# A change to a kernel

A Trainium2 kernel in raw Bass. Each change is traced through the code before it is run; then its result is given, and at the end why.

## The inputs

From the reference program:

~~~python
kernel_name = 'mk_gnn_resnorm_d4_gnn_r32_8f9b25'
~~~

The reference program's inputs, by name, type and shape:

~~~text
x: float32 [50000, 128]
src: int32 [25000]
dst: int32 [25000]
edge_attr_16: float32 [25000, 16]
L0_gnn_W_neigh: float32 [256, 128]
L0_gnn_b_neigh: float32 [128]
L1_gnn_W1: float32 [128, 128]
L1_gnn_W2: float32 [128, 128]
L2_gnn_Wl: float32 [512, 128]
L2_gnn_bl: float32 [512]
L2_gnn_Wr: float32 [512, 128]
L2_gnn_br: float32 [512]
L2_gnn_We: float32 [512, 16]
L2_gnn_att: float32 [4, 128]
L2_gnn_conv_bias: float32 [128]
L2_gnn_g1: float32 [128]
L2_gnn_beta1: float32 [128]
L2_gnn_W1: float32 [256, 128]
L2_gnn_b1: float32 [256]
L2_gnn_W2: float32 [128, 256]
L2_gnn_b2: float32 [128]
L2_gnn_g2: float32 [128]
L2_gnn_beta2: float32 [128]
L3_gnn_W1: float32 [128, 128]
L3_gnn_att_src1: float32 [2, 64]
L3_gnn_att_dst1: float32 [2, 64]
L3_gnn_b1: float32 [128]
L3_gnn_Wsk1: float32 [128, 128]
L3_gnn_bsk1: float32 [128]
L3_gnn_W2: float32 [128, 128]
L3_gnn_att_src2: float32 [2, 64]
L3_gnn_att_dst2: float32 [2, 64]
L3_gnn_b2: float32 [128]
L3_gnn_Wsk2: float32 [128, 128]
L3_gnn_bsk2: float32 [128]
~~~

## The kernel

This version passes the check below. Parts that the changes do not touch are left out, as marked.

~~~python
from contextlib import ExitStack
import numpy as np
import concourse.bass as bass
from concourse import mybir
F32, I32, F16, BF16, U16 = mybir.dt.float32, mybir.dt.int32, mybir.dt.float16, mybir.dt.bfloat16, mybir.dt.uint16
ALU, ACT, AX = mybir.AluOpType, mybir.ActivationFunctionType, mybir.AxisListType
P = 128
D = 128
NODES, EDGES = 50000, 25000
GB = 4
BLOCK = P * GB
SLOT = 4
NB = SLOT * -(-NODES // (SLOT * BLOCK))
NPAD = NB * BLOCK
GC, SLOTS = 7, 4
TURN = GC * SLOTS
J = TURN * -(-EDGES // (P * TURN))
EPAD = P * J
TURNS = J // TURN
ROW = D + 4
HEADS, HD = 4, 4 * D
ATT_IN = 16
WD = 2 + ATT_IN
WS = 2
LOW = 256
HIGH = NPAD // LOW
BIG = 1.0e30
GCN_BETA = (float(np.log(np.float32(1.5))), float(np.log(np.float32(1.25))))
# ... lines 29 to 40 stand in the diff
assert NPAD % LOW == 0 and HIGH <= LOW and J % TURN == 0
assert NPAD % TILE == 0 and TILES % TILE_TURN == 0 and EPAD % TILE == 0 and EQ <= P and J == 2 * EQ and STEPS <= 512
class Phase:
    def __init__(self, nc, name, freed=""):
        self.nc, self.name, self.stack, self.sems = nc, name, ExitStack(), []
# ... lines 46 to 50 left out
    def sb(self, name, shape, dt=F32):
        return self.stack.enter_context(self.nc.sbuf_tensor(f"{self.name}_{name}", shape, dt))
    def ps(self, name, shape, dt=F32):
        return self.stack.enter_context(self.nc.psum_tensor(f"{self.name}_{name}", shape, dt))
# ... lines 55 to 67 left out
def slot_sems(ph, name, slots=SLOT):
    sems = Slots(ph.sem(f"{name}{s}") for s in range(slots))
    if name in ph.freed_names:
        sems.base = 1
        ph.freed.append(sems)
    return sems
def done(engine, sems, turn, s, per_turn=1):
    engine.wait_ge(sems[s], (turn + 1) * per_turn + sems.base)
def free(engine, sems, turn, s, per_turn=1):
    assert sems.base == 1
    engine.wait_ge(sems[s], turn * per_turn + 1)
def bank_free(engine, sems, turn, s, per_turn=1, banks=1):
# ... lines 80 to 89 left out
def constants(nc, keep, stack):
    def sb(name, shape, dt=F32):
        return stack.enter_context(nc.sbuf_tensor(name, shape, dt))
    keep.ident, keep.ones = sb("ident", [P, P]), sb("ones", [P, P])
    keep.ident_h, keep.ones_h = sb("ident_h", [P, P], F16), sb("ones_h", [P, P], F16)
    keep.tri_h, keep.iota_h = sb("tri_h", [P, P], F16), sb("iota_h", [P, LOW], F16)
    keep.ones_b, keep.ident_b = sb("ones_b", [P, P], BF16), sb("ident_b", [P, P], BF16)
    keep.eps, keep.minus_half, keep.minus_one = (sb(n, [P, GB]) for n in ("eps", "minus_half", "minus_one"))
    keep.node_of, keep.from_one, keep.chunk_no = sb("node_of", [P, TILE]), sb("from_one", [P, STEPS]), sb("chunk_no", [P, 2])
    with Phase(nc, "const") as ph:
        node_i, from_one_i, chunk_i = ph.sb("node_i", [P, TILE], I32), ph.sb("from_one_i", [P, STEPS], I32), ph.sb("chunk_i", [P, 2], I32)
        iota_i, filled, iota_done = ph.sb("iota_i", [P, LOW], I32), ph.sem("filled"), ph.sem("iota_done")
        shaped = ph.sem("shaped")
        with nc.Block() as block:
            @block.gpsimd
            def _(pool):
                pool.memset(keep.ident[:, :], 0.0).then_inc(filled, 1)
                pool.memset(keep.ones[:, :], 1.0).then_inc(filled, 1)
                pool.memset(keep.ones_h[:, :], 1.0).then_inc(filled, 1)
                pool.iota(iota_i[:, :], [[1, LOW]], base=0, channel_multiplier=0).then_inc(iota_done, 1)
                pool.iota(node_i[:, :], [[1, 2], [2, P]], base=0, channel_multiplier=0).then_inc(iota_done, 1)
                pool.iota(from_one_i[:, :], [[1, STEPS]], base=1, channel_multiplier=0).then_inc(iota_done, 1)
# ... lines 112 to 131 left out
def sort_pass(nc, keep, name, words, digits, high, load, target):
    with Phase(nc, name, freed="written") as ph:
# ... lines 134 to 159 left out
        scattered, written = slot_sems(ph, "scattered", SLOTS), slot_sems(ph, "written", SLOTS)
# ... lines 161 to 260 left out
def load_edges(nc, src, dst, attr):
    def load(block, ph, pay, loaded):
        ends = ph.sb("ends", [P, 2, J], I32)
        ends_in = ph.sem("ends_in")
        n = 16 if attr is not None else 0
        @block.sync
        def _(sp):
            keys = (dst, src) if attr is not None else (src, dst)
            for i, a in enumerate(keys):
                sp.dma_start(ends[:, i, :], a.rearrange("(p j) -> p j", p=P)).then_inc(ends_in, 16)
            if attr is not None:
                sp.dma_start(pay[:, :, 2:2 + ATT_IN], attr.rearrange("(p j) a -> p j a", p=P)).then_inc(loaded, 16)
        @block.gpsimd
        def _(pool):
            pool.wait_ge(ends_in, 32)
            pool.tensor_copy(pay[:, :, 0], ends[:, 0, :]).then_inc(loaded, 1)
            pool.tensor_copy(pay[:, :, 1], ends[:, 1, :]).then_inc(loaded, 1)
        return n + 2
    return load
def load_sorted(rows):
    def load(block, ph, pay, loaded):
        @block.sync
        def _(sp):
            sp.dma_start(pay[:, :, :], rows.rearrange("(p j) w -> p j w", p=P)).then_inc(loaded, 16)
        return 16
    return load
# ... lines 287 to 295 left out
def edge_tables(nc, keep, name, rows, words, stack, full):
    e = Edges()
    def sb(n, shape, dt=F32):
        return stack.enter_context(nc.sbuf_tensor(f"{name}_{n}", shape, dt))
# ... lines 300 to 315 left out
    with Phase(nc, name + "t") as ph:
        pay, key = ph.sb("pay", [P, J, words]), ph.sb("key", [P, J])
        after, before = ph.sb("after", [P, 1]), ph.sb("before", [P, 1])
# ... lines 319 to 326 left out
        with nc.Block() as block, nc.allow_non_contiguous_dma(reason="one word of an edge's payload"):
# ... lines 328 to 385 left out
            def _(pe):
                pe.wait_ge(diag_ready, 2)
                pe.matmul(spread[:, :, :], keep.ones[:, :], diag[:, :, :], start=True, stop=True).then_inc(spread_done, 1)
# ... lines 389 to 427 left out
class Places:
# ... lines 429 to 434 left out
    def wait(self, place):
        self.engine.wait_ge(self.sem, self.first + place)
def edge_sum(nc, keep, name, e, agg, prepare, table=None, fetched=0):
    out_width = agg.shape[1]
    with Phase(nc, name, freed="written") as ph:
# ... lines 440 to 445 left out
        gathered = slot_sems(ph, "gathered", SLOTS)
        scattered, written = slot_sems(ph, "scattered", SLOTS), slot_sems(ph, "written", SLOTS)
        step, summed = ph.sem("step"), ph.sem("summed")
        carried, fix_in, fix_done, fix_out = ph.sem("carried"), ph.sem("fix_in"), ph.sem("fix_done"), ph.sem("fix_out")
        with nc.Block() as block:
# ... lines 451 to 509 left out
            def _(dve):
# ... lines 511 to 514 left out
                with dve.Fori(0, TURNS) as turn:
                    count = Places(dve, step, turn * per_turn)
                    for s in range(SLOTS):
# ... lines 518 to 521 left out
                        def add_before(k, ready):
                            before = msg[:, s, k - 1, 0:D] if k else msg[:, (s - 1) % SLOTS, GC - 1, 0:D]
                            count.wait(max(ready, add_before.last))
# ... lines 525 to 529 left out
                        count.wait(count.n)
# ... lines 531 to 540 left out
def walk_tables(nc, keep, name, rows, words, stack):
    e = Edges()
    def sb(n, shape, dt=F32):
        return stack.enter_context(nc.sbuf_tensor(f"{name}_{n}", shape, dt))
    e.other_i, e.krel = sb("other_i", [P, J], I32), sb("krel", [P, STEPS])
    e.table, e.close = sb("table", [1, BATCHES, WORDS], U16), sb("close", [1, TILES], U16)
    with Phase(nc, name + "w") as ph:
# ... lines 548 to 551 left out
        begun, opened = ph.sb("begun", [EQ, 2, STEPS], BF16), ph.sb("opened", [EQ, 2, TILES], BF16)
        chosen, tile_off = ph.sb("chosen", [EQ, 2, STEPS], BF16), ph.sb("tile_off", [P, STEPS])
        chunk_i, tile_i = ph.sb("chunk_i", [1, BATCHES, STEPB], I32), ph.sb("tile_i", [1, BATCHES, STEPB], I32)
        bank_i, four_i = ph.sb("bank_i", [1, BATCHES, STEPB], I32), ph.sb("four_i", [1, BATCHES, STEPB], I32)
        begun_ps, opened_ps = ph.ps("begun_ps", [P, 512]), ph.ps("opened_ps", [P, 512])
        high_ps, low_ps, other_ps = ph.ps("high_ps", [P, 512]), ph.ps("low_ps", [P, 512]), ph.ps("other_ps", [P, 2, TILE])
        loaded, chain, marked, counted = ph.sem("loaded"), ph.sem("chain"), ph.sem("marked"), ph.sem("counted")
        picked, keyed, turned = ph.sem("picked"), ph.sem("keyed"), ph.sem("turned")
        with nc.Block() as block:
# ... lines 561 to 568 left out
            def _(dve):
# ... lines 570 to 572 left out
                link(dve.tensor_scalar(high_i[:, :], key_i[:, :], LOW.bit_length() - 1, None, ALU.logical_shift_right))
# ... lines 574 to 577 left out
                for h in range(2):
                    dve.tensor_scalar(begun[:, h, :], keep.from_one[0:EQ, :], starts[:, h:h + 1], None, ALU.is_ge)\
                        .then_inc(marked, 1)
                for h in range(2):
                    dve.tensor_scalar(opened[:, h, :], keep.from_one[0:EQ, 0:TILES], seen[:, h:h + 1], None, ALU.is_ge)\
                        .then_inc(marked, 1)
                link(dve.tensor_scalar(low_i[:, :], key_i[:, :], LOW - 1, None, ALU.bitwise_and))
                dve.tensor_copy(high[:, :], high_i[:, :]).then_inc(marked, 1)
                dve.tensor_copy(low[:, :], low_i[:, :]).then_inc(marked, 1)
                dve.wait_ge(counted, 1)
                for h in range(2):
                    dve.tensor_scalar(chosen[:, h, :], begun_ps[0:EQ, 0:STEPS], keep.chunk_no[0:EQ, h:h + 1], None, ALU.is_equal)\
                        .then_inc(picked, 1)
                link(dve.tensor_tensor(tile_off[:, :], begun_ps[:, 0:STEPS], keep.from_one[:, :], ALU.subtract))
                flat = [a[:, :, :].rearrange("o b k -> o (b k)") for a in (chunk_i, tile_i)]
                link(dve.tensor_scalar(flat[0], begun_ps[0:1, 0:STEPS], -1.0, None, ALU.add))
                link(dve.tensor_scalar(flat[1], tile_off[0:1, :], -1.0, None, ALU.mult))
# ... lines 595 to 603 stand in the diff
                link(dve.tensor_tensor(tile_off[:, :], tile_off[:, :], high_ps[:, 0:STEPS], ALU.add))
                link(dve.scalar_tensor_tensor(e.krel[:, :], tile_off[:, :], float(TILE), low_ps[:, 0:STEPS], ALU.mult, ALU.add))
            @block.tensor
            def _(pe):
# ... lines 608 to 612 left out
                for h in range(2):
                    pe.matmul(begun_ps[:, 0:STEPS], keep.ones_b[0:EQ, :], begun[:, h, :], start=h == 0, stop=h == 1)
                for h in range(2):
                    ins = pe.matmul(opened_ps[:, 0:TILES], keep.ones_b[0:EQ, :], opened[:, h, :], start=h == 0, stop=h == 1)
                ins.then_inc(counted, 1)
                pe.wait_ge(picked, 2)
                for of, to in ((high, high_ps), (low, low_ps)):
                    for h in range(2):
                        ins = pe.matmul(to[:, 0:STEPS], of[:, h * P:(h + 1) * P], chosen[:, h, :], start=h == 0, stop=h == 1)
# ... lines 622 to 625 left out
def walk(nc, keep, name, e, rows, table, summed, out, start):
    width, fetched = out.shape[1], table.shape[1]
    with Phase(nc, name) as ph:
        hot = ph.sb("hot", [P, HOTS, STEPB, TILE])
        ev = ph.sb("ev", [P, EV, 2, width])
        bank = ph.ps("bank", [P, RING * 512])
        got = [ph.sem(f"got{n}") for n in range(7)]
        ready, hot_ready, steps_done = ph.sem("ready"), ph.sem("hot_ready"), ph.sem("steps_done")
        begun, taken, cleared = ph.sem("begun"), ph.sem("taken"), ph.sem("cleared")
        stored = [ph.sem(f"stored{k}") for k in range(EV)]
        start.memory(ph)
        with nc.Block() as block:
            @block.gpsimd
            def _(pool):
                def landed(g):
                    pool.wait_ge(got[g % 7], 64 * (g // 7 + 1))
                    pool.sem_inc(ready, 1)
                for g in range(J // 4):
                    for c in range(4 * g, 4 * g + 4):
                        pool.indirect_dma_start(out=rows[:, c, 0:fetched], out_offset=None, in_=table,
# ... lines 646 to 652 left out
            def _(dve):
                start.prepare(dve, rows)
                with dve.Fori(0, BATCHES // HOTS) as turn:
                    for s in range(HOTS):
                        dve.wait_ge(steps_done, turn * (HOTS * STEPB) + (s + 1) * STEPB)
                        for k in range(STEPB):
                            ins = dve.tensor_scalar(hot[:, s, k, :], keep.node_of[:, :],
                                                    e.krel[:, bass.ds(turn * (HOTS * STEPB) + s * STEPB + k, 1)], None, ALU.is_equal)
                        ins.then_inc(hot_ready, 1)
            @block.tensor
            def _(pe):
                for k in range(RING):
# ... lines 665 to 667 left out
                flat = e.table[:, :, :].rearrange("o b w -> o (b w)")
                with pe.Fori(0, BATCHES // HOTS) as turn:
                    for s in range(HOTS):
                        why = "walk_tables counts steps, chunks and tiles"
                        _, word = nc.values_load_multi_w_load_instructions(
# ... lines 673 to 682 stand in the diff
                                ins = pe.matmul(bank[:, bass.ds(to * 512 + h * width, summed)], hot[:, s, k, h * P:(h + 1) * P],
                                                rows[:, bass.ds(chunk, 1), 0:summed], start=False, stop=False, skip_group_check=True)
                            ins.then_inc(steps_done, 1)
            @block.scalar
            def _(act):
                def tile_bank(k):
                    return bank[:, k % RING * 512:k % RING * 512 + 2 * width].rearrange("p (h d) -> p h d", h=2)
                for k in range(EV):
                    act.sem_inc(stored[k], 16)
                act.sem_inc(taken, 1)
                act.wait_ge(cleared, 1)
                for k in range(RING - 1):
                    start.begin(act, 0, k, tile_bank(k), False).then_inc(begun, 1)
                act.sem_inc(steps_done, HOTS * STEPB)
                def tiles(turn, last):
                    for k in range(TILE_TURN):
                        if k % 4 == 0:
                            _, v = nc.values_load_multi_w_load_instructions(
                                e.close[0:1, bass.ds(turn * TILE_TURN + k, 4)], engines=[mybir.EngineType.Activation], min_val=0,
                                max_val=STEPS + HOTS * STEPB, skip_runtime_bounds_check_because="walk_tables counts steps")
                        act.wait_ge(stored[k % EV], turn * (16 * TILE_TURN // EV) + 16 * (k // EV + 1))
# ... lines 704 to 706 left out
                        start.begin(act, turn, k + RING - 1, tile_bank(k + RING - 1), last).then_inc(begun, 1)
                with act.Fori(0, TILES // TILE_TURN - 1) as turn:
                    tiles(turn, False)
                tiles(TILES // TILE_TURN - 1, True)
            @block.sync
            def _(sp):
                for k in range(FED):
                    start.load(sp, 0, k)
                def tiles(turn, last):
                    for k in range(TILE_TURN):
                        sp.wait_ge(taken, turn * TILE_TURN + k + 2)
                        sp.dma_start(tile_rows(out, turn, k), ev[:, k % EV, :, :]).then_inc(stored[k % EV], 16)
# ... lines 719 to 723 left out
                for k in range(EV):
                    sp.wait_ge(stored[k], 16 * (TILES // EV + 1))
# ... lines 726 to 769 left out
class PrepareAttention:
# ... lines 771 to 775 left out
    def __call__(self, dve, turn, s, msg, count, add_before):
        cols = bass.ds(turn * TURN + s * GC, GC)
        ready = count(dve.tensor_tensor(
# ... lines 779 to 784 left out
class PrepareGatv2:
    steps = (HEADS - 1) * GC
    def __init__(self, keep, xt, wl, bl_parts, alpha):
        self.keep, self.xt, self.wl, self.bl_parts, self.alpha = keep, xt, wl, bl_parts, alpha
    def start(self, block, ph, msg, cleared, written):
# ... lines 790 to 815 left out
        def _(pe):
            def product(turn, c):
# ... lines 818 to 825 left out
    def __call__(self, dve, turn, s, msg, count, add_before):
        ready = [0] * GC
        def head(k, h):
            c = s * GC + k
            part, weight = self.xl_ps[k][:, h * D:(h + 1) * D], self.alpha[:, h, bass.ds(turn * TURN + c, 1)]
            if h == 1:
                dve.wait_ge(self.first_head, turn * TURN + c + 1)
            else:
                count.wait(ready[k])
            ready[k] = count(dve.scalar_tensor_tensor(msg[:, s, k, 0:D], part, weight, msg[:, s, k, 0:D],
                                                      ALU.mult, ALU.add))
        for k in range(0, GC, 2):
# ... lines 838 to 843 left out
            count.wait(ready[pair[-1]])
# ... lines 845 to 852 left out
class Steps:
    def __init__(self, engine, sem, turn, per_turn):
        self.engine, self.sem, self.first, self.per_turn, self.n = engine, sem, turn * per_turn, per_turn, 0
    def __call__(self, ins):
        ins.then_inc(self.sem, 1)
        self.n += 1
    def wait(self):
        self.engine.wait_ge(self.sem, self.first + self.n)
# ... lines 861 to 863 left out
def norm_sums(dve, aside, r, stats, mv, done):
# ... lines 865 to 867 left out
    aside.wait()
# ... lines 869 to 874 left out
def norm_scale(pool, keep, st, mv, rstd, done):
    st(pool.tensor_tensor(rstd, mv[:, :, 1], keep.eps[:, :], ALU.add))
    st.wait()
    pool.tensor_tensor(rstd, rstd, keep.minus_half[:, :], ALU.pow).then_inc(done, 1)
def norm_shift(pool, keep, st, mv, rstd, shift, done):
    st(pool.tensor_tensor(rstd, mv[:, :, 1], keep.eps[:, :], ALU.add))
    st.wait()
    st(pool.tensor_tensor(rstd, rstd, keep.minus_half[:, :], ALU.pow))
    st.wait()
    st(pool.tensor_tensor(shift, mv[:, :, 0], rstd, ALU.mult))
    st.wait()
# ... lines 886 to 898 left out
def pipeline(engine, *stages, per_turn=SLOT, total=NB):
    first = max(lag for lag, _ in stages) // per_turn + 1
    def steps(turn, peeled):
        for s in range(per_turn):
            for lag, fn in stages:
                if not peeled or 0 <= turn * per_turn + s - lag < total:
                    fn(turn + (s - lag) // per_turn, (s - lag) % per_turn)
    for turn in range(first):
        steps(turn, True)
    with engine.Fori(first, total // per_turn) as turn:
        steps(turn, False)
    for turn in range(total // per_turn, total // per_turn + first):
        steps(turn, True)
def node_sage(nc, keep, x, agg, w, bias, y1):
    with Phase(nc, "n0", freed="turned added stored y_ready x1_ready sums_ready meaned inverted") as ph:
        wa, wb, b, b_rest = ph.sb("wa", [P, D]), ph.sb("wb", [P, D]), ph.sb("b", [1, D]), ph.sb("b_rest", [1, D])
        bias_part, bias_parts = [ph.sb(f"bias_part{i}", [1, D], BF16) for i in range(3)], ph.sb("bias_parts", [3, GB, D], BF16)
# ... lines 916 to 922 stand in the diff
        stats, mv, rstd = ph.sb("stats", [P, SLOT, GB, 6]), ph.sb("mv", [P, SLOT, GB, 2]), ph.sb("rstd", [P, SLOT, GB])
        xt_ps = [ph.ps(f"xt_ps{q}", [P, GB, P]) for q in range(BANKS)]
        at_ps = [ph.ps(f"at_ps{q}", [P, GB, P]) for q in range(BANKS)]
        y_ps = [ph.ps(f"y_ps{s}", [P, GB, D]) for s in range(SLOT)]
        w_ready = ph.sem("w_ready")
        chain, parts_split, parts_in = ph.sem("chain"), ph.sem("parts_split"), ph.sem("parts_in")
        weights, added = ph.sem("weights"), slot_sems(ph, "added")
        x_in, ag_in = slot_sems(ph, "x_in"), slot_sems(ph, "ag_in")
        stored = slot_sems(ph, "stored")
        turned, moved, y_ready, x1_ready, steps = (
            slot_sems(ph, "turned"), slot_sems(ph, "moved"), slot_sems(ph, "y_ready"), slot_sems(ph, "x1_ready"), ph.sem("steps"))
        sums_ready, rstd_ready, cleared, norm_step = (
            slot_sems(ph, "sums_ready"), slot_sems(ph, "rstd_ready"), ph.sem("cleared"), ph.sem("norm_step"))
        with nc.Block() as block:
# ... lines 937 to 948 left out
                        sp.wait_ge(turned[s], used)
                        sp.dma_start(xs[:, s], block_rows(x, turn, s)).then_inc(x_in[s], 16)
                        sp.dma_start(ag[:, s], block_rows(agg, turn, s)).then_inc(ag_in[s], 16)
            @block.gpsimd
# ... lines 953 to 959 stand in the diff
                    free(pool, added, turn, s)
                    pool.tensor_tensor(q[:, s, 0, :], ag[:, s, :, D], keep.ones[:, 0:GB], ALU.add).then_inc(counted[s], 1)
# ... lines 962 to 971 stand in the diff
                    st(pool.tensor_tensor(rstd[:, s, :], mv[:, s, :, 1], keep.minus_half[:, :], ALU.pow))
                    st.wait()
# ... lines 974 to 980 stand in the diff
                pe.wait_ge(parts_in, 16 * 3 * GB)
                def turn_over(turn, s):
                    done(pe, x_in, turn, s, 16)
                    done(pe, meaned, turn, s)
# ... lines 985 to 990 left out
                def product(turn, s):
                    done(pe, moved, turn, s, 2)
                    free(pe, x1_ready, turn, s)
                    pe.matmul(y_ps[s][:, :, :], keep.ones_b[0:3, :], bias_parts[:, :, :], start=True, stop=False, skip_group_check=True)
                    for g in range(GB):
                        pe.matmul(y_ps[s][:, g, :], xt[:, s, g, :], wa[:, :], start=False, stop=False, skip_group_check=True)
# ... lines 997 to 1003 stand in the diff
                act.wait_ge(cleared, 2)
                def apply(turn, s):
                    done(act, rstd_ready, turn, s)
                    free(act, stored, turn, s, 16)
                    done(act, meaned, turn, s)
                    act.activation(o[:, s, :, D], rq[:, s, 0, :], ACT.Copy).then_inc(inverted[s], 1)
                    norm_act(act, y_ps[s], rstd[:, s], shift[:, s], o[:, s]).then_inc(x1_ready[s], 1)
                def store(turn, s):
                    done(act, x1_ready, turn, s)
                    done(act, added, turn, s)
                    act.dma_start(block_rows(y1, turn, s), o[:, s]).then_inc(stored[s], 16)
                def move(turn, s):
                    done(act, turned, turn, s)
# ... lines 1017 to 1023 stand in the diff
            def _(dve):
                dve.memset(ninths[:, :], 2.0 / 9.0).then_inc(cleared, 1)
                dve.memset(o[:, :, :, :], 0.0).then_inc(cleared, 1)
                dve.wait_ge(cleared, 2)
# ... lines 1028 to 1033 left out
                def sums(turn, s):
                    st = Steps(dve, steps, turn * SLOT + s, NORM_STEPS + GB)
# ... lines 1036 to 1039 left out
                    st.wait()
# ... lines 1041 to 1044 left out
                    st.wait()
                    dve.scalar_tensor_tensor(mv[:, s, :, 1], mv[:, s, :, 1], LN_EPS, q[:, s, 0, :], ALU.add, ALU.mult).then_inc(sums_ready[s], 1)
                def mean(turn, s):
                    st = Steps(dve, mean_steps, turn * SLOT + s, 2)
                    done(dve, ag_in, turn, s, 16)
                    st(dve.tensor_scalar(q[:, s, 1, :], ag[:, s, :, D], 1.0, None, ALU.max))
                    st.wait()
                    done(dve, counted, turn, s)
                    free(dve, inverted, turn, s)
                    st(dve.reciprocal(rq[:, s], q[:, s]))
# ... lines 1055 to 1061 stand in the diff
        near = ph.sb("near", [P, D])
        ys, ag = ph.sb("ys", [P, SLOT, GB, ROW]), ph.sb("ag", [P, SLOT, GB, D])
        t, xp, xt = ph.sb("t", [P, SLOT, GB, D]), ph.sb("xp", [P, SLOT, GB, D]), ph.sb("xt", [P, SLOT, GB, P])
        o, r = ph.sb("o", [P, SLOT, GB, D]), ph.sb("r", [P, SLOT, GB, D])
# ... lines 1066 to 1070 left out
        y_in, ag_in, stored = slot_sems(ph, "y_in"), slot_sems(ph, "ag_in"), slot_sems(ph, "stored")
        own_ready, xp_ready, turned, moved, y_ready, out_ready = (
            slot_sems(ph, n) for n in ("own_ready", "xp_ready", "turned", "moved", "y_ready", "out_ready"))
        sums_ready, rstd_ready, pool_step, steps = slot_sems(ph, "sums_ready"), slot_sems(ph, "rstd_ready"), ph.sem("pool_step"), ph.sem("steps")
        with nc.Block() as block:
# ... lines 1076 to 1087 left out
            def _(pool):
                def deviation(turn, s):
                    st = Steps(pool, pool_step, turn * SLOT + s, 2)
                    done(pool, sums_ready, turn, s)
                    st(pool.tensor_tensor(rstd[:, s, :], mv[:, s, :, 1], keep.minus_half[:, :], ALU.pow))
                    st.wait()
                    st(pool.tensor_tensor(shift[:, s, :], mv[:, s, :, 0], rstd[:, s, :], ALU.mult))
                    st.wait()
                    pool.tensor_tensor(shift[:, s, :], shift[:, s, :], keep.minus_one[:, :], ALU.mult).then_inc(rstd_ready[s], 1)
                pipeline(pool, (4, deviation))
            @block.tensor
            def _(pe):
# ... lines 1100 to 1104 left out
                def turn_over(turn, s):
# ... lines 1106 to 1110 left out
                def product(turn, s):
# ... lines 1112 to 1118 left out
            def _(act):
# ... lines 1120 to 1124 left out
                def apply(turn, s):
# ... lines 1126 to 1128 left out
                def move(turn, s):
# ... lines 1130 to 1132 left out
                def store(turn, s):
                    done(act, out_ready, turn, s)
                    act.dma_start(block_rows(x2, turn, s), o[:, s]).then_inc(stored[s], 16)
# ... lines 1136 to 1139 left out
            def _(dve):
# ... lines 1141 to 1159 left out
                def sums(turn, s):
# ... lines 1161 to 1164 left out
                    st.wait()
# ... lines 1166 to 1168 left out
                    st.wait()
# ... lines 1170 to 1173 left out
                    st.wait()
# ... lines 1175 to 1183 left out
ATT_PARTS = ((0, 0), (0, 1), (0, 2), (1, 0), (1, 1), (2, 0))
PARTS_IN = len(ATT_PARTS) * ATT_IN + 3
def gatv2_weights(nc, keep, stack, w):
    g = Keep()
    def sb(name, shape, dt=F32):
        return stack.enter_context(nc.sbuf_tensor(f"gat2_{name}", shape, dt))
    g.wl, g.wr, g.att = sb("wl", [P, HD]), sb("wr", [P, HD]), sb("att", [P, HD])
    g.edge, g.bl_parts = sb("edge", [PARTS_IN, HD], BF16), sb("bl_parts", [3, HD], BF16)
    with Phase(nc, "g2w") as ph:
        both = ph.sb("both", [1, 3, HD])
        part, bias_part = ([ph.sb(f"{n}{i}", [1, HD], BF16) for i in range(3)] for n in ("part", "bias_part"))
# ... lines 1195 to 1198 left out
        with nc.Block() as block:
            @block.sync
            def _(sp):
# ... lines 1202 to 1210 left out
                for i in range(3):
                    row = len(ATT_PARTS) * ATT_IN + i
                    sp.dma_start(g.edge[row:row + 1, :], bias_part[i][0:1, :]).then_inc(spread, 16)
                    sp.dma_start(g.bl_parts[i:i + 1, :], part[i][0:1, :]).then_inc(spread, 16)
# ... lines 1215 to 1226 left out
def gatv2_logits(nc, keep, e, g, x, xt, logits):
    with Phase(nc, "lg", freed="turned") as ph:
# ... lines 1229 to 1237 left out
        sums = ph.sb("sums", [P, 2, HEADS, GC])
# ... lines 1239 to 1241 left out
        gathered = slot_sems(ph, "gathered", SLOTS)
        turned = slot_sems(ph, "turned", SLOTS)
# ... lines 1244 to 1246 left out
        with nc.Block() as block:
# ... lines 1248 to 1265 left out
            def _(pe):
                def turn_over(turn, c):
# ... lines 1268 to 1276 left out
                def product(turn, c):
# ... lines 1278 to 1286 left out
            def _(act):
                ph.free_slots(act)
                def move(turn, c):
# ... lines 1290 to 1300 left out
            def _(dve):
                ones = len(ATT_PARTS) * ATT_IN
                dve.memset(parts[:, :, :, ones:PARTS_IN], 1.0).then_inc(parts_ready, 1)
                def split(turn, c):
# ... lines 1305 to 1310 left out
                    def part(first, count):
                        return parts[:, q, :, first * ATT_IN:(first + count) * ATT_IN].rearrange("p k (n a) -> p k n a", n=count)
                    st(dve.tensor_copy(part(0, 3), att.unsqueeze(2).broadcast_to([P, GC, 3, ATT_IN])))
                    st.wait()
                    st(dve.tensor_tensor(rest[:, q], att, parts[:, q, :, 0:ATT_IN], ALU.subtract))
                    st.wait()
                    st(dve.tensor_copy(part(3, 2), rest[:, q].unsqueeze(2).broadcast_to([P, GC, 2, ATT_IN])))
                    st.wait()
                    st(dve.tensor_tensor(rest[:, q], rest[:, q], parts[:, q, :, 3 * ATT_IN:4 * ATT_IN], ALU.subtract))
                    st.wait()
                    dve.tensor_copy(parts[:, q, :, 5 * ATT_IN:6 * ATT_IN], rest[:, q]).then_inc(parts_ready, 1)
                def move(turn, c):
# ... lines 1323 to 1329 left out
                def score(turn, c):
# ... lines 1331 to 1334 left out
                    for h in range(HEADS):
                        part = slice(h * D, (h + 1) * D)
# ... lines 1337 to 1339 left out
                    if k == GC - 1:
                        dve.wait_ge(scored, turn * TURN + c + 1)
                        dve.tensor_copy(logits[:, :, bass.ds(turn * TURN + s * GC, GC)], sums[:, s % 2]).then_inc(grouped, 1)
                pipeline(dve, (0, split), (4, move), (5, leaky), (6, score), per_turn=TURN, total=J)
SLOPE = 0.2
def softmax(nc, keep, e, heads, logits, out, name, make_logits=None, top=None, total=None):
    with Phase(nc, name) as ph:
        mem = reduce_memory(ph, heads)
        red = ph.sb("red", [P, heads, J])
        chain, ready, done = ph.sem("chain"), ph.sem("ready"), ph.sem("done")
        top = top if top is not None else red[:, :, :]
        with nc.Block() as block:
            @block.vector
            def _(dve):
# ... lines 1354 to 1358 left out
                dve.sem_inc(ready, 1)
                dve.wait_ge(done, 1)
                sums = total if total is not None else red[:, :, :]
# ... lines 1362 to 1367 left out
            def _(act):
                act.wait_ge(ready, 1)
# ... lines 1370 to 1374 left out
def gatv2_edges(nc, keep, e, w, x, agg):
    with ExitStack() as stack:
# ... lines 1377 to 1379 left out
        alpha = stack.enter_context(nc.sbuf_tensor("alpha", [P, HEADS, J], F32))
# ... lines 1381 to 1383 left out
def gat_edges(nc, keep, name, e, h, agg):
    with ExitStack() as stack:
        def sb(n, shape):
            return stack.enter_context(nc.sbuf_tensor(f"{name}_{n}", shape, F32))
# ... lines 1388 to 1391 left out
        with Phase(nc, name + "g", freed="kept") as ph:
# ... lines 1393 to 1395 left out
            gathered, kept = slot_sems(ph, "gathered", SLOTS), slot_sems(ph, "kept", SLOTS)
# ... lines 1397 to 1443 left out
def node_gatv2(nc, keep, x2, agg, w, gat, x3, h3):
    with Phase(nc, "n2", freed="f_ready h_out h_ready y_ready turned3 x3_out turned1 x3_ready scaled2 sums1") as ph:
# ... lines 1446 to 1462 left out
        x_in, ag_in, x3_out, h_out = (slot_sems(ph, n) for n in ("x_in", "ag_in", "x3_out", "h_out"))
        x_added = slot_sems(ph, "x_added")
        scaled2a = ph.sem("scaled2a")
        added, sums1, rstd1, normed1, scaled1 = (slot_sems(ph, n) for n in ("added", "sums1", "rstd1", "normed1", "scaled1"))
        turned1, moved1, f_ready, gelued, y_ready = (slot_sems(ph, n) for n in ("turned1", "moved1", "f_ready", "gelued", "y_ready"))
        sums2, rstd2, scaled2 = (slot_sems(ph, n) for n in ("sums2", "rstd2", "scaled2"))
        sums3, rstd3, x3_ready = (slot_sems(ph, n) for n in ("sums3", "rstd3", "x3_ready"))
        turned3, moved3, h_ready, h_kept = (slot_sems(ph, n) for n in ("turned3", "moved3", "h_ready", "h_kept"))
# ... lines 1471 to 1473 left out
        with nc.Block() as block, nc.allow_non_contiguous_dma(reason="the FFN's first bias, a column for each half"):
# ... lines 1475 to 1498 left out
            def _(pool):
                pool.wait_ge(w_ready, 1)
                def add(turn, s):
                    done(pool, x_in, turn, s, 16)
                    free(pool, turned1, turn, s)
                    pool.tensor_tensor(r1[:, s], xs[:, s], wide(vec["conv_bias"][:, :]), ALU.add).then_inc(added[s], 1)
# ... lines 1505 to 1507 left out
                def deviation(i, sums, out):
# ... lines 1509 to 1520 left out
            def _(dve):
# ... lines 1522 to 1533 left out
                def wait(sem, turn, s):
                    dve.wait_ge(sem, turn * SLOT + s + 1)
# ... lines 1536 to 1543 left out
                def statistics(i, r):
                    def fn(turn, s):
                        if i == 2:
                            done(dve, scaled2, turn, s)
                        else:
                            wait(summed[i], turn, s)
# ... lines 1550 to 1553 left out
                def together(i, out):
                    def fn(turn, s):
                        wait(taken[i], turn, s)
# ... lines 1557 to 1571 left out
                def second_residual(turn, s):
                    done(dve, rstd2, turn, s)
                    done(dve, x_added, turn, s)
                    wait(scaled2a, turn, s)
# ... lines 1576 to 1664 left out
class Attend:
    FIRST_STEPS, LAST_STEPS = 6, 3
    def __init__(self, ph, hs, ag):
# ... lines 1668 to 1674 left out
        self.h_in, self.ag_in = slot_sems(ph, "h_in"), slot_sems(ph, "ag_in")
        self.less_ready, self.exps_ready, self.share_ready = (slot_sems(ph, n) for n in ("less_ready", "exps_ready", "share_ready"))
        self.u_ready = slot_sems(ph, "u_ready")
# ... lines 1678 to 1681 left out
    def first(self, dve, turn, s):
        a, h = self, GAT_HEADS
        st = Steps(dve, a.steps[0], turn * SLOT + s, a.FIRST_STEPS)
# ... lines 1685 to 1689 left out
        st.wait()
        st(dve.scalar_tensor_tensor(a.own[:, s], a.own[:, s], SLOPE, a.own[:, s], ALU.mult, ALU.max))
        st(dve.tensor_tensor(a.top[:, s], a.top[:, s], a.ag[:, s, :, D:D + h], ALU.add))
        st.wait()
        st(dve.tensor_tensor(a.most[:, s], a.top[:, s], a.own[:, s], ALU.max))
        st.wait()
# ... lines 1696 to 1701 left out
    def last(self, dve, turn, s):
        a = self
        st = Steps(dve, a.steps[1], turn * SLOT + s, a.LAST_STEPS)
        done(dve, a.exps_ready, turn, s)
        st(dve.tensor_tensor(a.total[:, s], a.ag[:, s, :, D + GAT_HEADS:ROW], a.exps[:, s, 0], ALU.mult))
        st.wait()
        st(dve.scalar_tensor_tensor(a.total[:, s], a.total[:, s], 1e-16, a.exps[:, s, 1], ALU.add, ALU.add))
        st.wait()
        free(dve, a.u_ready, turn, s)
        st(dve.reciprocal(a.total[:, s], a.total[:, s]))
        st.wait()
# ... lines 1713 to 1721 left out
def node_gat(nc, keep, x3, h3, agg, one, two, s2, h2):
    with Phase(nc, "n3", freed="h_out product_ready r_ready share_ready exps_ready u_ready s_out turned added") as ph:
# ... lines 1724 to 1732 left out
        x_in, added, turned, moved, r_ready, relued = (slot_sems(ph, n) for n in ("x_in", "added", "turned", "moved", "r_ready", "relued"))
        weighed = slot_sems(ph, "weighed")
        product_ready, s_ready, h_kept, s_out, h_out = (slot_sems(ph, n) for n in ("product_ready", "s_ready", "h_kept", "s_out", "h_out"))
        n_weights = 16 * 9
        with nc.Block() as block, nc.allow_non_contiguous_dma(reason="two biases, a float on each partition"):
            @block.sync
            def _(sp):
# ... lines 1740 to 1746 left out
                with sp.Fori(0, NTURN) as turn:
                    used = sp.snap(turn + 1)
                    for s in range(SLOT):
                        sp.wait_ge(turned[s], used)
                        sp.wait_ge(added[s], used)
# ... lines 1752 to 1754 left out
            def _(pool):
                pool.wait_ge(w_ready, 1)
                def add(turn, s):
                    done(pool, x_in, turn, s, 16)
                    free(pool, s_out, turn, s, 16)
                    pool.tensor_tensor(xb[:, s], xs[:, s], wide(bias2[:, :]), ALU.add).then_inc(added[s], 1)
# ... lines 1761 to 1783 left out
            def _(pe):
                pe.wait_ge(w_ready, 1)
                def turn_over(turn, s):
# ... lines 1787 to 1800 left out
                def product(turn, s):
# ... lines 1802 to 1811 left out
            def _(act):
                ph.free_slots(act)
                act.wait_ge(w_ready, 1)
                def store(turn, s):
                    done(act, s_ready, turn, s)
                    act.dma_start(block_rows(s2, turn, s), xb[:, s]).then_inc(s_out[s], 16)
# ... lines 1818 to 1824 left out
                def move(turn, s):
# ... lines 1826 to 1836 left out
def node_last(nc, keep, s2, h2, agg, out):
    with Phase(nc, "n4", freed="weighed stored share_ready exps_ready u_ready out_ready sums_ready") as ph:
# ... lines 1839 to 1842 left out
        s_in, sums_ready, rstd_ready, out_ready, stored = (slot_sems(ph, n) for n in ("s_in", "sums_ready", "rstd_ready", "out_ready", "stored"))
        shift, own_steps, weighed = ph.sb("shift", [P, SLOT, GB]), ph.sem("own_steps"), slot_sems(ph, "weighed")
        dve_steps, pool_steps = ph.sem("dve_steps"), ph.sem("pool_steps")
        with nc.Block() as block:
            @block.sync
            def _(sp):
                with sp.Fori(0, NTURN) as turn:
                    used = sp.snap(turn + 1)
                    for s in range(SLOT):
                        sp.wait_ge(weighed[s], used)
                        a.load(sp, turn, s, used, h2, agg)
                        sp.dma_start(ss[:, s], block_rows(s2, turn, s)).then_inc(s_in[s], 16)
            @block.gpsimd
            def _(pool):
                def deviation(turn, s):
# ... lines 1858 to 1860 left out
                def own(turn, s):
# ... lines 1862 to 1864 left out
                    st.wait()
# ... lines 1866 to 1869 left out
            def _(dve):
                def sums(turn, s):
# ... lines 1872 to 1876 left out
                    st.wait()
# ... lines 1878 to 1884 left out
            def _(act):
                ph.free_slots(act)
                def store(turn, s):
                    done(act, out_ready, turn, s)
                    act.dma_start(block_rows(out, turn, s), os[:, s]).then_inc(stored[s], 16)
                def apply(turn, s):
# ... lines 1891 to 1896 left out
def find_descents(nc, keep, dst, descents):
    with Phase(nc, "fd") as ph:
# ... lines 1899 to 1901 left out
        loaded, chain, counted, summed, preset = (ph.sem(n) for n in ("loaded", "chain", "counted", "summed", "preset"))
        view = dst.rearrange("(p j) -> p j", p=P)
        with nc.Block() as block, nc.allow_non_contiguous_dma(reason="the first edge of each partition"):
# ... lines 1905 to 1910 left out
            def _(dve):
# ... lines 1912 to 1916 left out
                dve.tensor_reduce(count[:, :], flags[:, :], AX.X, ALU.add).then_inc(counted, 1)
# ... lines 1918 to 1920 left out
            def _(pe):
                pe.wait_ge(counted, 1)
                pe.matmul(total_ps[:, :], keep.ones[:, :], count[:, :], start=True, stop=True).then_inc(summed, 1)
def lay_out_sorted(nc, src, dst, attr, target):
    with Phase(nc, "lo") as ph:
        pay = ph.sb("pay", [P, J, WD])
        loaded, stored = ph.sem("loaded"), ph.sem("stored")
        with nc.Block() as block:
            n_loads = load_edges(nc, src, dst, attr)(block, ph, pay, loaded)
            @block.scalar
            def _(act):
                act.wait_ge(loaded, n_loads)
                act.dma_start(target.rearrange("(p j) w -> p j w", p=P), pay[:, :, :]).then_inc(stored, 16)
                act.wait_ge(stored, 16)
# ... lines 1935 to 1941 stand in the diff
    with ExitStack() as stack:
        keep = Keep()
        constants(nc, keep, stack)
        descents = stack.enter_context(nc.sbuf_tensor("descents", [P, 1], I32))
        find_descents(nc, keep, dst, descents)
        unsorted = nc.values_load(descents[0:1, 0:1], min_val=0, max_val=EPAD)
        with nc.If(unsorted > 0):
            sort_pass(nc, keep, "d1", WD, LOW, False, load_edges(nc, src, dst, attr), by_dst[0])
# ... lines 1950 to 1960 stand in the diff
            with nc.sbuf_tensor("y_rows", [P, J, ROW], F32) as rows:
                walk(nc, keep, "e1a", on_src, rows, y1, D, m1, FromRows(y1))
                walk(nc, keep, "e1b", on_src, rows, m1, D, z2, FromScaledRows(m1))
            node_gcn(nc, keep, y1, z2, (gcn["W1"], gcn["W2"]), GCN_BETA, x2)
        to_dst = edge_tables(nc, keep, "e", by_dst[1], WD, stack, True)
# ... lines 1966 to 1971 left out
def kernel(**inputs):
# ... lines 1973 to 1987 left out
    src, dst = (take(n, padded(inputs[n], EPAD, NPAD - 1)) for n in ("src", "dst"))
    attr = take("edge_attr_16", padded(inputs["edge_attr_16"], EPAD, 0))
# ... lines 1990 to 1996 left out
    gnn(nc, x, src, dst, attr, {"W": sage["W_neigh"], "b": sage["b_neigh"]}, gcn, gat2, gat, out)
    r = run_bass_kernel_spmd(nc, [arrays], core_ids=[0])
    return r.results[0]["out"][:NODES]
~~~

## The check

Each version is built for the chip and then run in the instruction-level simulator with its race detector on. The run must end, and the outputs must be finite and agree with the reference within bounds. A version can fail by a data race, a semaphore race, a deadlock, NaN or inf, wrong values, a read of memory that it has not written, or a refusal by the build. The simulator fills memory that was never written with NaN and refuses most reads of bytes that still belong to an earlier tile. The race detector takes semaphore waits and drains, with what follows from them, as order. Queue order serves between TensorE's matmuls and transposes, except in the row-tile case below; on another engine it does not order a compute instruction's write after an earlier compute instruction's read, whatever the distance. It also counts as data races, when nothing orders them, two engines on one PSUM bank and 32-partition quadrant, reads included; two matmuls from different row tiles of one tiling mode into one bank and quadrant; and two Pool instructions in which different Q7 cores both read or both write the same 16 partitions, the cores being counted from each operand's start partition. A wait on an engine's compute instruction covers its earlier compute instructions. Most reads of SBUF or PSUM bytes last written under another tensor's name are refused, padding included.

## Change 1, to the kernel above

~~~diff
--- before.py
+++ after.py
@@ -29,12 +29,11 @@
 FAR = 65536.0
 TILE = 2 * P
 TILES = NPAD // TILE
-STEPB = 11
-HALF = 6
-WORDS = STEPB + 4
-STEPS = -(-(TILES + J - 1) // (2 * STEPB)) * 2 * STEPB
+RING, HOTS = 8, 3
+STEPB = 6
+WORDS = STEPB + 2
+STEPS = -(-(TILES + J - 1) // (HOTS * STEPB)) * HOTS * STEPB
 BATCHES = STEPS // STEPB
-RING, HOTS = 8, 2
 EQ = EPAD // TILE
 EV, FED = 4, 10
 TILE_TURN = 40
@@ -595,9 +594,8 @@
                 link(dve.tensor_scalar(bank_i[:, :, :], tile_i[:, :, :], RING - 1, 8, ALU.bitwise_and, ALU.logical_shift_left))
                 link(dve.tensor_scalar(four_i[:, :, :], chunk_i[:, :, :], 2, None, ALU.logical_shift_right))
                 dve.tensor_tensor(e.table[:, :, 0:STEPB], chunk_i[:, :, :], bank_i[:, :, :], ALU.add)
-                for n, k in enumerate((HALF - 1, STEPB - 1)):
-                    dve.tensor_scalar(e.table[:, :, STEPB + 2 * n], four_i[:, :, k], 1.0, None, ALU.add)
-                    dve.tensor_scalar(e.table[:, :, STEPB + 2 * n + 1], tile_i[:, :, k], 1.0, None, ALU.add)
+                dve.tensor_scalar(e.table[:, :, STEPB], four_i[:, :, STEPB - 1], 1.0, None, ALU.add)
+                dve.tensor_scalar(e.table[:, :, STEPB + 1], tile_i[:, :, STEPB - 1], 1.0, None, ALU.add)
                 dve.scalar_tensor_tensor(e.close[:, :], opened_ps[0:1, 0:TILES], float(HOTS * STEPB - 1),
                                          keep.from_one[0:1, 0:TILES], ALU.add, ALU.add)
                 dve.wait_ge(keyed, 1)
@@ -673,10 +671,9 @@
                             flat[0:1, bass.ds(turn * (HOTS * WORDS) + s * WORDS, WORDS)], engines=[mybir.EngineType.PE],
                             min_val=0, max_val=RING << 8, skip_runtime_bounds_check_because=why)
                         pe.wait_ge(hot_ready, turn * HOTS + s + 1)
+                        pe.wait_ge(ready, word[STEPB])
+                        pe.wait_ge(begun, word[STEPB + 1])
                         for k in range(STEPB):
-                            if k % HALF == 0:
-                                pe.wait_ge(ready, word[STEPB + k // HALF * 2])
-                                pe.wait_ge(begun, word[STEPB + k // HALF * 2 + 1])
                             chunk = nc.s_assert_within(word[k] & 255, 0, J - 1, skip_runtime_bounds_check_because=why)
                             to = nc.s_assert_within(word[k] >> 8, 0, RING - 1, skip_runtime_bounds_check_because=why)
                             for h in range(2):
@@ -916,7 +913,7 @@
         xs, ag = ph.sb("xs", [P, SLOT, GB, D]), ph.sb("ag", [P, SLOT, GB, ROW])
         shift, q, part = ph.sb("shift", [P, SLOT, GB]), ph.sb("q", [P, SLOT, 2, GB]), ph.sb("part", [P, SLOT, GB])
         rq, ninths = ph.sb("rq", [P, SLOT, 2, GB]), ph.sb("ninths", [P, GB])
-        counted, meaned, inverted = slot_sems(ph, "counted"), slot_sems(ph, "meaned"), slot_sems(ph, "inverted")
+        counted, mixed, meaned, inverted = (slot_sems(ph, n) for n in ("counted", "mixed", "meaned", "inverted"))
         mean_steps, pool_step = ph.sem("mean_steps"), ph.sem("pool_step")
         o = ph.sb("o", [P, SLOT, GB, ROW])
         xt, at = ph.sb("xt", [P, SLOT, GB, P]), ph.sb("at", [P, SLOT, GB, P])
@@ -953,7 +950,7 @@
             def _(pool):
                 pool.wait_ge(cleared, 2)
                 def degree(turn, s):
-                    st = Steps(pool, pool_step, turn * SLOT + s, 2)
+                    st = Steps(pool, pool_step, turn * SLOT + s, 1)
                     done(pool, ag_in, turn, s, 16)
                     free(pool, sums_ready, turn, s)
                     free(pool, meaned, turn, s)
@@ -962,10 +959,7 @@
                     done(pool, counted, turn, s)
                     st(pool.tensor_tensor(part[:, s, :], q[:, s, 0, :], ninths[:, :], ALU.mult))
                     st.wait()
-                    st(pool.tensor_tensor(part[:, s, :], part[:, s, :], keep.ones[:, 0:GB], ALU.add))
-                    st.wait()
-                    free(pool, stored, turn, s, 16)
-                    pool.tensor_tensor(o[:, s, :, D + 1], part[:, s, :], q[:, s, 0, :], ALU.mult).then_inc(added[s], 1)
+                    pool.tensor_tensor(part[:, s, :], part[:, s, :], keep.ones[:, 0:GB], ALU.add).then_inc(mixed[s], 1)
                 def deviation(turn, s):
                     st = Steps(pool, norm_step, turn * SLOT + s, 2)
                     done(pool, sums_ready, turn, s)
@@ -974,7 +968,11 @@
                     st(pool.tensor_tensor(shift[:, s, :], mv[:, s, :, 0], rstd[:, s, :], ALU.mult))
                     st.wait()
                     pool.tensor_tensor(shift[:, s, :], shift[:, s, :], keep.minus_one[:, :], ALU.mult).then_inc(rstd_ready[s], 1)
-                pipeline(pool, (0, degree), (3, deviation))
+                def factor(turn, s):
+                    done(pool, mixed, turn, s)
+                    free(pool, stored, turn, s, 16)
+                    pool.tensor_tensor(o[:, s, :, D + 1], part[:, s, :], q[:, s, 0, :], ALU.mult).then_inc(added[s], 1)
+                pipeline(pool, (0, degree), (3, deviation), (3, factor))
             @block.tensor
             def _(pe):
                 pe.wait_ge(w_ready, 1)
@@ -997,7 +995,7 @@
                         ins = pe.matmul(y_ps[s][:, g, :], at[:, s, g, :], wb[:, :], start=False, stop=g == GB - 1,
                                         skip_group_check=True)
                     ins.then_inc(y_ready[s], 1)
-                pipeline(pe, (2, product), (0, turn_over))
+                pipeline(pe, (2, product), (1, turn_over))
             @block.scalar
             def _(act):
                 ph.free_slots(act)
@@ -1017,7 +1015,7 @@
                     free(act, y_ready, turn, s)
                     act.activation(xt[:, s], xt_ps[s % BANKS][:, :, :], ACT.Copy).then_inc(moved[s], 1)
                     act.activation(at[:, s], at_ps[s % BANKS][:, :, :], ACT.Copy).then_inc(moved[s], 1)
-                pipeline(act, (3, apply), (0, move), (3, store))
+                pipeline(act, (4, apply), (1, move), (4, store))
                 for s in range(SLOT):
                     done(act, stored, NTURN - 1, s, 16)
             @block.vector
@@ -1055,7 +1053,7 @@
                     st.wait()
                     dve.tensor_tensor(ag[:, s, :, 0:D], ag[:, s, :, 0:D], rq[:, s, 1, :].unsqueeze(2).broadcast_to([P, GB, D]),
                                       ALU.mult).then_inc(meaned[s], 1)
-                pipeline(dve, (2, sums), (0, mean))
+                pipeline(dve, (0, mean), (3, sums))
 def node_gcn(nc, keep, y1, agg, w, beta, x2):
     with Phase(nc, "n1", freed="xp_ready turned y_ready sums_ready stored out_ready") as ph:
         w1, w2, wm, mix_t = ph.sb("w1", [P, D]), ph.sb("w2", [P, D]), ph.sb("wm", [P, D]), ph.sb("mix_t", [P, D])
@@ -1935,7 +1933,7 @@
 def gnn(nc, x, src, dst, attr, sage, gcn, gat2, gat, out):
     def dram(name, shape):
         return nc.dram_tensor(name, shape, F32, kind="Internal").ap()
-    by_dst, by_src = [dram(f"by_dst{i}", (EPAD, WD)) for i in range(2)], [dram(f"by_src{i}", (EPAD, WS)) for i in range(2)]
+    by_dst, by_src = [dram(f"by_dst{i}", (EPAD, WD)) for i in range(2)], dram("by_src", (EPAD, WS))
     agg_dst, m1 = dram("agg_dst", (NPAD, ROW)), dram("m1", (NPAD, ROW))
     y1, h3, h4 = (dram(n, (NPAD, ROW)) for n in ("y1", "h3", "h4"))
     z2, x2, x3, s4 = (dram(n, (NPAD, D)) for n in ("z2", "x2", "x3", "s4"))
@@ -1950,11 +1948,10 @@
             sort_pass(nc, keep, "d2", WD, HIGH, True, load_sorted(by_dst[0]), by_dst[1])
         with nc.Else():
             lay_out_sorted(nc, src, dst, attr, by_dst[1])
-        sort_pass(nc, keep, "s1", WS, LOW, False, load_edges(nc, src, dst, None), by_src[0])
-        sort_pass(nc, keep, "s2", WS, HIGH, True, load_sorted(by_src[0]), by_src[1])
+        sort_pass(nc, keep, "s2", WS, HIGH, True, load_edges(nc, src, dst, None), by_src)
         with ExitStack() as walk_stack:
             on_dst = walk_tables(nc, keep, "d", by_dst[1], WD, walk_stack)
-            on_src = walk_tables(nc, keep, "s", by_src[1], WS, walk_stack)
+            on_src = walk_tables(nc, keep, "s", by_src, WS, walk_stack)
             with nc.sbuf_tensor("x_rows", [P, J, ROW], F32) as rows:
                 walk(nc, keep, "e0", on_dst, rows, x, ROW, agg_dst, FromZero(ROW))
             node_sage(nc, keep, x, agg_dst, sage["W"], sage["b"], y1)
~~~

### Trace

1. The diff in order.
   - Constants: STEPB 11 to 6, HALF removed, WORDS 15 to 8, HOTS 2 to 3, STEPS formula. These touch `hot`, `e.table`, `e.close`, `steps_done` and `hot_ready`.
   - `walk_tables`: two summary words per batch instead of four.
   - `walk`: one pair of waits (`ready`, `begun`) per batch.
   - `node_sage`: new `mixed` semaphores. `degree` ends at `part`, and the write of `o[..., D+1]` moves to `factor` at lag 3.
   - Lags: PE `turn_over` 0 to 1; Act 3/0/3 to 4/1/4; DVE `sums` 2 to 3, placed after `mean`.
   - `gnn`: one source sort pass (`s2`, high digit) fed by `load_edges`; `by_src` becomes a single tensor.

2. Sizes. NB = 4*ceil(50000/2048) = 100, NPAD = 51200, TILES = 200, HIGH = 200. J = 28*7 = 196 and EPAD = 25088. TILES+J-1 = 395. The old STEPS is 18*22 = 396, and the new one is 22*18 = 396. BATCHES = 66 and 66/3 = 22 whole turns. `hot` goes from 22 KiB to 18 KiB per partition, so space shrinks. The asserts hold, STEPS <= 512 included.

3. Does the table line up with its reader? The table is [1, 66, 8]; words 0..5 hold chunk + bank, word 6 is `four_i[5]+1`, word 7 is `tile_i[5]+1`. The PE reads at turn*24 + s*8, at most 21*24+16 = 520, with 8 words ending at 528 = 66*8. All eight words are written, and `word[STEPB+1]` is word 7. The sources are linked before the unlinked writes, which touch disjoint columns.

4. Can a batch wait for a tile that only its own steps release? Act begins 7 tiles up front, then tile j+7 after taking tile j. If a batch starts at tile t, its last step is at most tile t+5, so `begun` needs t+6 increments. Tile t+5 is begun after tile t-2 is taken, and t-2 ended before this batch.
   - First batch: at most tile 5, 6 begun needed, 7 given.
   - Last batch, steps 390..395: step 395 is chunk 195, tile 200, needing 201 begun, hence tile 193 taken. Tile 193 ends no later than step 193+195 = 388, in an earlier batch.
   - `ready` depends only on gathers, which wait for nothing from the steps in the printed lines.
   No cycle appears.

5. The credit on `steps_done`. Act adds HOTS*STEPB = 18. DVE turn 0 waits 6, 12, 18 and passes. Turn 1, s=0 waits 18+6 = 24, meaning 6 real steps, exactly the readers of hot slot 0. Turn 21, s=2 waits 378+18 = 396, meaning 378 real steps, the previous use of slot 2. `e.close` adds 17 + from_one + opened, the last step's count plus 18; its maximum is 17+200+196 = 413, below the bound 414. The PE waits on `hot_ready` with turn*3+s+1, matching one increment per slot.

6. `node_sage` step counting. Does `degree` still match `Steps(..., 1)`? The only `st(...)` is the product into `part`; the addition increments `mixed[s]`. One increment per block and a wait on first+1 agree. `mixed` is not in the freed list and is only used through `done`, so turn 0 waits 1 and turn 24 waits 25, against 25 increments.

7. Pool hazards. `factor` reads `part` after `done(pool, mixed)` and q after the same wait, which covers the earlier q write. Can `degree` for block n overwrite `part` or q while `factor` n-4 reads? `free(pool, added, turn, s)` precedes it, and `added` is incremented by that very read. Block n-4's `factor` is issued in iteration n-1, before `degree` n, so the wait can be met. The Trainium skill says Pool order alone is no barrier; here semaphores carry every pair. q is also read by `sums` and `mean`, covered by `free(sums_ready)` and `free(meaned)`. The write of `o[..., D+1]` has `free(pool, stored, turn, s, 16)` right before it.

8. The removed `stored` wait in `degree`: did `deviation` lean on it? `shift` and `rstd` of n overwrite those of n-4, which Act reads. `deviation` waits `sums_ready` n, which follows the product n, which did `free(pe, x1_ready)` for n-4. That also orders `mv`, since `apply` n-4 waited on `rstd_ready` n-4. It holds without the removed line.

9. Deadlock over the new lags, iteration m.
   - DVE: mean(m) needs counted(m) and inverted(m-4); sums(m-3) needs y_ready(m-3).
   - Pool: degree(m) needs sums_ready(m-4), made in DVE iteration m-1, and added(m-4), made in Pool iteration m-1. deviation(m-3) needs sums(m-3) of DVE iteration m, itself fed by degree(m), already issued. factor(m-3) needs stored(m-7), Act iteration m-3.
   - PE: product(m-2) needs moved(m-2), Act iteration m-1, and x1_ready(m-6); turn_over(m-1) needs meaned(m-1), DVE iteration m-1.
   - Act: apply(m-4) needs rstd_ready(m-4), Pool iteration m-1; move(m-1) needs turned(m-1), PE iteration m, and y_ready(m-5), PE iteration m-3; store(m-4) needs added(m-4), Pool iteration m-1.
   - inverted(m-4) for mean(m) comes from Act iteration m, whose first stage leads back to DVE iteration m-1.
   - SP loads block m after turned(m-4), PE iteration m-3.
   Every chain falls to an earlier stage.

10. Pipeline ends. Act has lag 4, so first = 2: peeled turns 0 and 1, loop 2..24, peeled 25 and 26. Slot 0 at turn 25 gives block 96, and s=3 gives 99. Lag 1 at turn 25, s=0 gives block 99, once. DVE and Pool have first = 1; lag 3 finishes at turn 25, s=2. The final `stored` waits match.

11. PSUM in `node_sage`: apply(n) reads `y_ps[s]` after `rstd_ready`, which follows the DVE reads, and product(n+4) waits `x1_ready`. The xt bank waits inside `turn_over` are left out; they are unchanged and their arguments remain the true block index.

12. The single source pass. Is order by src>>8 enough? TILE = 256 = LOW, so chunks still meet tiles in rising order. In a step, `krel` is (tile_off + high)*256 + low per edge, compared with `node_of`, so order inside a tile does not matter; only the summation order changes. `load_edges(None)` puts src in column 0, dst in column 1 and returns 2, with the same "(p j)" layout as `load_sorted`. Padding keys 51199 give digit 199 < 200. The lines computing `starts` and `seen` are left out; the printed lines use the key only as high and low digits. `by_src` is passed whole to its writer and its reader.

13. Weighing: no fault follows from the printed lines. The riskiest new access is `factor`'s read of `part` and q three blocks later, closed by `free(pool, added, turn, s)` and `done(pool, mixed, turn, s)`. The remaining doubt is the unseen `starts`/`seen` code under a tile-only order. The forecast is a clean run.

Verdict before the run: it passes the check (chance of passing: 84 in 100).

### Result

The version passed the check. It also gave the right result on a Trainium2 chip.

## Why change 1 passed

A near version deadlocked:

~~~text
DeadlockException: Deadlock detected!
simulate(): machine quiescent with 8 timeline(s) still parked — deadlock:
  Core 0: DVE waits for PL, PL waits for DVE.
  The program has branches, so an instruction said to be still to come may never run.
  Core 0: DVE is stuck at I-6231 (EventSemaphore, just before kernel.py:1052): n0_counted3 (Sem103) is 0 and must be >= 1. PL I-5565 (TensorTensor, kernel.py:958) would add 1, but comes 7 instructions after I-5553, where PL is stuck; 1 more instruction would add to it.
[cut]
~~~

From that version to this one:

~~~diff
--- before.py
+++ after.py
@@ -973,5 +973,5 @@
                     free(pool, stored, turn, s, 16)
                     pool.tensor_tensor(o[:, s, :, D + 1], part[:, s, :], q[:, s, 0, :], ALU.mult).then_inc(added[s], 1)
-                pipeline(pool, (3, deviation), (3, factor), (0, degree))
+                pipeline(pool, (0, degree), (3, deviation), (3, factor))
             @block.tensor
             def _(pe):
~~~

The easiest place to break is the ring between Pool and DVE in `node_sage`. DVE now runs `pipeline(dve, (0, mean), (3, sums))`. In its fourth iteration `mean` of block 3 therefore comes before `sums` of block 0, and `mean` waits with `done(dve, counted, turn, s)` for Pool's `degree` of block 3. Pool's `deviation` of block 0 waits with `done(pool, sums_ready, turn, s)` for that same `sums`.

The line that keeps it right is `pipeline(pool, (0, degree), (3, deviation), (3, factor))`: `degree` of block 3 is issued before `deviation` of block 0. Its own waits reach back only to block -1, which the credits on the freed semaphores cover.

The near version put `degree` last. Its message has DVE stuck on `n0_counted3`, at 0 and needing 1. Pool's I-5565, which would add it, stands 7 instructions after I-5553, where Pool is stuck. The cut message does not print what I-5553 waits for; it is likely block 0's `sums_ready`.

The rule comes from the code and the message: each engine passes its own waits in program order, so an increment placed behind a wait that depends on it never arrives. This version passed the simulator and also gave the right result on the chip.

The trace in hindsight. Step 9 decided it: it lists `mean` needing `counted` of its own iteration, and `deviation` needing a `sums` that is "fed by degree(m), already issued". That is exactly the order the near version lacks, though the step never says that the order inside Pool's `pipeline` call is what matters. The recount gives 396 steps, 66 batches, a last table read of 520 to 527, a largest close value of 413 against 414, and 25 increments per slot. The result settles the doubt left in steps 12 and 13 about the unseen `starts` and `seen` code under the one-digit sort, for the tested inputs. Steps 4, 9 and 11 also leaned on left-out lines: Act's `taken` increments, the start of `sums`, and the bank waits inside `turn_over`.

To carry over. When the lags or the stage order of cross-engine pipelines change, write out one iteration for each engine and check that a stage which feeds the other engine's earlier stage is issued before the stage that waits for that engine's later one of the same iteration.
